# A change to a kernel

A Trainium2 kernel in raw Bass. Each change is traced through the code before it is run; then its result is given, and at the end why.

## The inputs

The reference program's inputs, by name, type and shape:

~~~text
x: float32 [8, 512, 512]
ctx_1024: float32 [8, 77, 512]
cond_1024: float32 [8, 512]
mask_BxS2_bf1: bool [8, 77]
mask_SxS_bk0: bool [512, 512]
L0_xcond_Wq: float32 [512, 512]
L0_xcond_bq: float32 [512]
L0_xcond_Wkv: float32 [512, 1024]
L0_xcond_bkv: float32 [1024]
L0_xcond_Wp: float32 [512, 512]
L0_xcond_bp: float32 [512]
L0_xcond_Wss_q: float32 [512, 1024]
L0_xcond_bss_q: float32 [1024]
L0_xcond_Wss_kv: float32 [512, 1024]
L0_xcond_bss_kv: float32 [1024]
L1_xcond_adaLN_W: float32 [512, 4608]
L1_xcond_adaLN_b: float32 [4608]
L1_xcond_norm1_w: float32 [512]
L1_xcond_qkv_W: float32 [512, 1536]
L1_xcond_attn_out_W: float32 [512, 512]
L1_xcond_normc_w: float32 [512]
L1_xcond_cq_W: float32 [512, 512]
L1_xcond_ck_W: float32 [512, 512]
L1_xcond_cv_W: float32 [512, 512]
L1_xcond_co_W: float32 [512, 512]
L1_xcond_norm2_w: float32 [512]
L1_xcond_mlp_W1: float32 [512, 2048]
L1_xcond_mlp_b1: float32 [2048]
L1_xcond_mlp_W2: float32 [2048, 512]
L1_xcond_mlp_b2: float32 [512]
~~~

## The kernel

This version passes the check below. Parts that the changes do not touch are left out, as marked.

~~~python
from contextlib import ExitStack
import numpy as np
import concourse.bass as bass
from concourse import mybir
F32 = mybir.dt.float32
F32R = mybir.dt.float32r
BF16 = mybir.dt.bfloat16
U8 = mybir.dt.uint8
ALU = mybir.AluOpType
ACT = mybir.ActivationFunctionType
AX_X = mybir.AxisListType.X
P = 128
B = 8
S = 512
D = 512
L = 77
NH = 16
HD = D // NH
KC = D // P
TT = S // P
HG = P // HD
NG = NH // HG
GL = HG * L
FF = 4 * D
NF = FF // P
EPS = 1e-5
SCALE = float(HD) ** -0.5
BIG = float(np.finfo(np.float32).max)
# ... lines 29 to 34 stand in the diff
        self.per, self.unit, self.base = per, unit, per if base is None else base
    @property
    def credit(self):
        return self.base * self.unit
    def at(self, b, k):
        return (b * self.per + (self.base + k)) * self.unit
PASSED = {}
def wait_apart(eng, sem, value):
    eng.wait_ge(sem, value)
    eng.sem_inc(PASSED[eng.engine], 1)
def one(ap3):
# ... lines 46 to 54 stand in the diff
    pass
def prologue(nc, k):
    with ExitStack() as ctx:
        def sb(name, shape, dt=F32):
            return ctx.enter_context(nc.sbuf_tensor("p_" + name, shape, dt))
        def ps(name):
            return ctx.enter_context(nc.psum_tensor("p_ps_" + name, [P, 512], F32))
        used = []
        def sem(name):
            used.append(ctx.enter_context(nc.semaphore("p_" + name)))
            return used[-1]
        cond = sb("cond", [B, 2, D])
        cond_t = sb("cond_t", [P, 2, KC, 32])
        bias_rows = sb("bias_rows", [P, 4, D])
        mod_rows = sb("mod_rows", [P, 4, D])
        mod_cols = sb("mod_cols", [P, 4, KC, P])
# ... lines 71 to 76 left out
        ctx_raw = sb("ctx_raw", [L, B, D])
        ctx_n = ring[4]
        ctx_nn = sb("ctx_nn", [L, B, D])
        ctx_t = sb("ctx_t", [P, 2, KC, B * L])
        stats = sb("stats", [L, B, 6])
# ... lines 82 to 87 left out
        keys = [sb(f"keys{n}", [P, 4 * L]) for n in range(2)]
        vals = [sb(f"vals{n}", [P, D]) for n in range(2)]
# ... lines 90 to 104 left out
        for w, bias, n, src in (("L0_xcond_Wss_q", "L0_xcond_bss_q", 2, 0), ("L0_xcond_Wss_kv", "L0_xcond_bss_kv", 2, 0),
                                ("L1_xcond_adaLN_W", "L1_xcond_adaLN_b", 9, 1)):
# ... lines 107 to 111 left out
        def _(sp):
            sp.dma_start(cond[:, 1, :], k.ins["cond_1024"]).then_inc(cond_in, 16)
            for n in range(8):
                w, _, c0, _ = blocks[n]
# ... lines 116 to 138 left out
            for layer in range(2):
                for m in range(KC):
                    for half in range(2):
                        sp.wait_ge(k_evac, n + 1)
                        sp.dma_start(k.keys[layer][4 * half:4 * half + 4, m].rearrange("b p t -> p b t"),
                                     keys[n % 2][:, :].rearrange("p (b t) -> p b t", b=4)).then_inc(k_out[n % 2], 16)
# ... lines 145 to 188 left out
        def _(dve):
# ... lines 190 to 233 left out
            for n in range(2 * len(vtiles)):
# ... lines 235 to 238 left out
                if n < len(vtiles):
                    dve.tensor_tensor(vals[n % 2][0:tn, :], acc[2 + n % 2][0:tn, :], bv_rows[0:tn, :], ALU.add).then_inc(v_evac, 1)
                else:
                    dve.tensor_copy(vals[n % 2][0:tn, :], acc[2 + n % 2][0:tn, :]).then_inc(v_evac, 1)
        @block.tensor
        def _(pe):
# ... lines 245 to 249 left out
            last.then_inc(cond_tp, 1)
            pe.wait_ge(cond_td, 1)
            for q in range(4):
# ... lines 253 to 255 left out
                for c in range(KC):
                    for n in mine:
                        r = 32 * (n % 4)
                        last = pe.matmul(acc[q][r:r + 32, :], cond_t[:, blocks[n][3], c, :], ring[n % 8][:, c, :],
                                         start=c == 0, stop=c == KC - 1)
                last.then_inc(rows_mm, 1)
            for q in range(4):
                n = P if q < 3 else 32
                pe.wait_ge(rows_done, q + 1)
                for c in range(KC):
                    last = pe.transpose(tp[q][:, c * P:c * P + n], mod_rows[0:n, q, c * P:(c + 1) * P], k.ident[0:n, 0:n])
                last.then_inc(cols_tp, 1)
            for n in range(16):
                src = ctx_raw if n < 8 else ctx_nn
                c, half = n % 8 // 2, n % 2
# ... lines 271 to 279 left out
                for j in range(4):
                    last = pe.transpose(tp[n % 4][:, j * L:(j + 1) * L], src[:, 4 * half + j, c * P:(c + 1) * P], k.ident[0:L, 0:L])
                last.then_inc(ctx_tp, 1)
# ... lines 283 to 285 left out
            for layer in range(2):
# ... lines 287 to 290 left out
                for i in range(8):
                    n, m, half = layer * 8 + i, i // 2, i % 2
                    if n >= 2:
                        pe.wait_ge(k_evac, n - 1)
                    for c in range(KC):
                        last = pe.matmul(acc[n % 2][:, 0:4 * L], wk[:, c, m * P:(m + 1) * P],
                                         ctx_t[:, 1 - layer, c, 4 * L * half:4 * L * half + 4 * L], start=c == 0, stop=c == KC - 1)
                    last.then_inc(k_mm, 1)
                for t, (t0, tn) in enumerate(vtiles):
                    n = layer * len(vtiles) + t
                    if n >= 2:
                        pe.wait_ge(v_evac, n - 1)
                    for c in range(KC):
                        w = wkv[:, c, D:2 * D] if layer == 0 else cv[:, c, :]
                        last = pe.matmul(acc[2 + n % 2][0:tn, :], ctx_t[:, 1 - layer, c, t0:t0 + tn], w, start=c == 0, stop=c == KC - 1)
                    last.then_inc(v_mm, 1)
        engines.close()
        with nc.Block() as tidy:
            @tidy.sync
            def _(sp):
                for s in used:
                    sp.sem_clear(s)
class Norm:
    def __init__(self, nc, ctx, tag):
        def count(name, per, unit=1):
            return Count(nc, ctx, f"{tag}_{name}", per, unit)
        self.x_in = count("x_in", 1, 16)
        self.stats_done = count("stats_done", TT)
        self.mean_var = count("mean_var", TT)
        self.var_eps_done = count("var_eps_done", 1)
        self.rstd_done = count("rstd_done", 1)
        self.normed = count("normed", TT)
# ... lines 323 to 333 stand in the diff
    wait_apart(pool, nm.mean_var.sem, nm.mean_var.at(n, TT))
    pool.tensor_scalar(bf["var_eps"][:, :], bf["mv"][:, :, 1], EPS, None, ALU.add).then_inc(nm.var_eps_done.sem, 1)
    pool.wait_ge(nm.var_eps_done.sem, nm.var_eps_done.at(n, 1))
    pool.tensor_tensor(bf["rstd"][:, :], bf["var_eps"][:, :], neg_half[:, :], ALU.pow).then_inc(nm.rstd_done.sem, 1)
def norm_apply(dve, nm, bf, n):
    dve.wait_ge(nm.rstd_done.sem, nm.rstd_done.at(n, 1))
    for t in range(TT):
        dve.tensor_scalar(bf["x"][:, t, :], bf["x"][:, t, :], bf["mv"][:, t, 0:1], bf["rstd"][:, t:t + 1],
                          ALU.subtract, ALU.mult).then_inc(nm.normed.sem, 1)
def norm_buffers(sb):
    return {"x": sb("x", [P, TT, D]), "stats": sb("stats", [P, TT, 6]), "mv": sb("mv", [P, TT, 2]),
            "rstd": sb("rstd", [P, TT]), "var_eps": sb("var_eps", [P, TT]), "mod": sb("mod", [P, 2, KC, 1])}
def mod_copy(dve, nm, bf, mod, b, n, used, used_at):
    dve.wait_ge(used.sem, used_at)
    dve.tensor_copy(bf["mod"][:, :, :, :], mod[:, :, :, bass.ds(b, 1)]).then_inc(nm.mod_done.sem, 1)
def split(dve, nm, n, c, full, high, low):
    dve.tensor_copy(high, full).then_inc(nm.high.sem, 1)
    dve.wait_ge(nm.high.sem, nm.high.at(n, c + 1))
    dve.tensor_tensor(low, full, high.bitcast(F32), ALU.subtract).then_inc(nm.low.sem, 1)
class Weights:
# ... lines 354 to 360 left out
        for n, (src, _, _, _) in enumerate(chunks):
# ... lines 362 to 364 left out
    def high(self, act, chunks):
        for n, (_, high, _, scale) in enumerate(chunks):
            act.wait_ge(self.chunk_in[n % 4], 16 * (n // 4 + 1))
            if scale != 1.0:
                act.mul(self.stage[:, n % 4, :], self.stage[:, n % 4, :], scale).then_inc(self.scaled, 1)
                act.wait_ge(self.scaled, 1 + sum(c[3] != 1.0 for c in chunks[:n]))
            act.copy(high, self.stage[:, n % 4, :]).then_inc(self.high_done, 1)
    def low(self, dve, chunks):
        for n, (_, high, low, _) in enumerate(chunks):
            dve.wait_ge(self.high_done, n + 1)
            dve.tensor_tensor(low, self.stage[:, n % 4, :], high.bitcast(F32), ALU.subtract).then_inc(self.low_done, 1)
def weight_chunks(w, cols, high, low, scale=1.0):
    return [(w[c * P:(c + 1) * P, cols], high[:, c, :], low[:, c, :], scale) for c in range(KC)]
class CrossCounts:
    def __init__(self, nc, ctx):
        def count(name, per, unit=1):
            return Count(nc, ctx, f"x_{name}", per, unit)
        self.norm = Norm(nc, ctx, "x")
        self.keys_in = count("keys_in", HG, 16)
        self.vals_in = count("vals_in", 1, 16)
        self.gate_in = count("gate_in", 1, 16)
        self.res_in = count("res_in", 1, 16)
        self.dense_mm = count("dense_mm", 8)
        self.dense_out = count("dense_out", 8)
        self.scored = count("scored", 16)
        self.masked = count("masked", 16)
        self.row_max = count("row_max", 16)
        self.shifted = count("shifted", 16)
        self.exped = count("exped", 16)
        self.summed = count("summed", 16)
        self.inverted = count("inverted", 16)
        self.probs = count("probs", 16)
        self.turned = count("turned", 16)
        self.turned_out = count("turned_out", 16)
        self.attended = count("attended", NG)
        self.att_high = count("att_high", NG)
        self.att_low = count("att_low", NG)
        self.projected = count("projected", TT)
        self.gated = count("gated", TT)
        self.added = count("added", TT)
        self.stored = Count(nc, ctx, "x_stored", 1, 16, base=0)
def cross_phase(nc, k, c, layer, src, dst):
    with ExitStack() as ctx:
        def sb(name, shape, dt=F32):
            return ctx.enter_context(nc.sbuf_tensor(f"x{layer}_" + name, shape, dt))
        def ps(name):
            return ctx.enter_context(nc.psum_tensor(f"x{layer}_ps_" + name, [P, 512], F32))
        off = layer * B
        nm = c.norm
        if layer == 0:
            wq, wo, mod, gate_op = "L0_xcond_Wq", "L0_xcond_Wp", k.mod[0], ALU.add
        else:
            wq, wo, mod, gate_op = "L1_xcond_cq_W", "L1_xcond_co_W", k.mod[2], ALU.mult
# ... lines 418 to 433 stand in the diff
        bq = sb("bq", [P, KC])
        mask = sb("mask", [P, L])
        if layer == 1:
            mask_u8, ctx_mask = sb("mask_u8", [P, B * L], U8), sb("ctx_mask", [P, B * L])
        dense, score_ps, turn_ps = [ps(f"dense{n}") for n in range(2)], [ps(f"score{n}") for n in range(2)], [ps(f"turn{n}") for n in range(2)]
        att_ps, out_ps = ps("att"), ps("out")
        wt = Weights(nc, ctx, f"x{layer}", res)
        bq_in, keys_zeroed, mask_done = (ctx.enter_context(nc.semaphore(f"x{layer}_{x}")) for x in ("bq_in", "keys_zeroed", "mask_done"))
        mask_in = bq_in
        chunks = weight_chunks(k.ins[wq], slice(0, D), wqh, wql) + weight_chunks(k.ins[wo], slice(0, D), woh, wol)
        def heads4(ap):
            return ap.rearrange("p (h t) -> p h t", h=HG)
# ... lines 446 to 479 stand in the diff
                sp.sem_inc(nm.x_in.sem, nm.x_in.credit)
                for q in (c.keys_in, c.vals_in, c.gate_in, c.res_in):
                    sp.sem_inc(q.sem, q.credit)
# ... lines 483 to 493 stand in the diff
                wait_apart(sp, c.attended.sem, c.attended.at(b + off, 0))
                sp.dma_start(vals[:, :], k.vals[layer][bass.ds(b * L, L), :]).then_inc(c.vals_in.sem, 16)
            def load_res(b, first=False):
                if layer == 1:
                    wait_apart(sp, c.gated.sem, c.gated.at(b + off, 0))
                    sp.dma_start(gate[:, :], k.gates[1][bass.ds(b, 1), :].rearrange("o n -> (o n)").partition_broadcast(P)).then_inc(c.gate_in.sem, 16)
                if not (layer == 0 and first):
                    wait_apart(sp, c.stored.sem, c.stored.at(b + off, 0))
                sp.dma_start(res[:, :, :], row(src, b)).then_inc(c.res_in.sem, 16)
            load_x(0)
            wt.load(sp, chunks)
            if layer == 0:
                sp.dma_start(bq[:, :], k.ins["L0_xcond_bq"].rearrange("(c p) -> p c", p=P), allow_slow_non_contiguous=True).then_inc(bq_in, 16)
# ... lines 507 to 595 stand in the diff
                dve.sem_inc(c.masked.sem, c.masked.credit)
            wt.low(dve, chunks)
            if layer == 1:
# ... lines 599 to 618 stand in the diff
                    raw = out
# ... lines 620 to 714 stand in the diff
    with ExitStack() as ctx:
        def sb(name, shape, dt=F32):
            return ctx.enter_context(nc.sbuf_tensor("s_" + name, shape, dt))
        def ps(name):
            return ctx.enter_context(nc.psum_tensor("s_ps_" + name, [P, 512], F32))
        def count(name, per, unit=1, base=None):
            return Count(nc, ctx, "s_" + name, per, unit, base)
        mod = k.mod[1]
        nm = Norm(nc, ctx, "s")
        gate_in, res_in = count("gate_in", 1, 16), count("res_in", 1, 16)
        stored = count("stored", 1, 16, base=0)
        dense_mm = count("dense_mm", 16)
        act_dense = count("act_dense", 8)
        cos_done, shuffled = count("cos_done", 8), count("shuffled", 8)
        sin_done, roped = count("sin_done", 8), count("roped", 8)
        qk_high, qk_low = count("qk_high", 8), count("qk_low", 8)
        stack_in = [count(f"stack_in{w}", 12 * NG, 16) for w in range(2)]
        scored, masked, exped, inverted, probs_done = (count(x, 2 * HS) for x in ("scored", "masked", "exped", "inverted", "probs_done"))
        turned, turned_out = count("turned", 2 * HS), count("turned_out", 2 * HS)
        attended, att_out = count("attended", 2 * NG), count("att_out", 2 * NG)
        projected, gated_done, added = count("projected", TT), count("gated_done", TT), count("added", TT)
        mask_in, mask_done, rope_in, wo_in = (ctx.enter_context(nc.semaphore("s_" + x)) for x in ("mask_in", "mask_done", "rope_in", "wo_in"))
        bf = norm_buffers(sb)
        res = bf["x"]
        wh, wl = sb("wh", [P, KC, 3 * D], F32R), sb("wl", [P, KC, 3 * D], F32R)
        wo = sb("wo", [P, KC, D])
        full = sb("full", [P, 2, S])
        xh, xl = sb("xh", [P, KC, S], F32R), sb("xl", [P, KC, S], F32R)
        rope = sb("rope", [P, 2, S // 2])
        with_cos, swapped = sb("with_cos", [P, 2, S]), sb("swapped", [P, 2, S])
        parts = sb("parts", [P, 2, 2, S], F32R)
        stacks = [sb(f"stack{w}", [3 * HD, 2 * HG, S], F32R) for w in range(2)]
        vals = [sb(f"vals{n}", [P, TT, D]) for n in range(2)]
        mask_add = sb("mask_add", [P, TT, S], BF16)
        scores = sb("scores", [P, 2, S])
        low_score, sums, inv = sb("low_score", [P, PR]), sb("sums", [P, PR]), sb("inv", [P, PR])
        probs = sb("probs", [P, PR, S])
        probs_t = sb("probs_t", [P, HG, KC, S // 2])
        att = sb("att", [P, NG, S])
        gate, gated = sb("gate", [P, D]), sb("gated", [P, 2, D])
        mask_u8 = gated[:, 0, :].bitcast(U8).rearrange("p (t n) -> p t n", t=TT)
        dense, score_ps, turn_ps = [ps(f"dense{n}") for n in range(2)], [ps(f"score{n}") for n in range(2)], [ps(f"turn{n}") for n in range(2)]
        att_ps, out_ps = ps("att"), ps("out")
# ... lines 758 to 761 left out
        def schedule(eng, lag, head, tail, norm_in, norm_out, qk, value, project):
            def entry(b, par, before, after):
# ... lines 764 to 797 left out
        def nothing(*_):
            pass
# ... lines 800 to 806 left out
            def load_x(b):
                sp.dma_start(bf["x"][:, :, :], row(src, b)).then_inc(nm.x_in.sem, 16)
            def load_res(b):
                wait_apart(sp, gated_done.sem, gated_done.at(b, 0))
                sp.dma_start(gate[:, :], k.gates[0][bass.ds(b, 1), :].rearrange("o n -> (o n)").partition_broadcast(P)).then_inc(gate_in.sem, 16)
                sp.dma_start(res[:, :, :], row(src, b)).then_inc(res_in.sem, 16)
# ... lines 813 to 868 left out
            def project(b, t):
                if t == 0:
                    pool.wait_ge(res_in.sem, res_in.at(b, 1))
                pool.wait_ge(gated_done.sem, gated_done.at(b, t + 1))
                pool.tensor_tensor(res[:, t, :], res[:, t, :], gated[:, t % 2, :], ALU.add).then_inc(added.sem, 1)
                if t == TT - 1:
                    pool.wait_ge(added.sem, added.at(b, TT))
                    pool.dma_start(row(dst, b), res[:, :, :]).then_inc(stored.sem, 16)
# ... lines 877 to 886 left out
                    act.wait_ge(dense_mm.sem, dense_mm.at(b, dense_slot("norm", ch) + 1))
                    act.wait_ge(nm.low.sem, nm.low.at(b, ch - 1))
                    act.activation(full[:, ch % 2, :], dense[ch % 2][:, :], ACT.Identity, bias=bf["mod"][:, 1, ch, :],
                                   scale=bf["mod"][:, 0, ch, :]).then_inc(act_dense.sem, 1)
# ... lines 891 to 963 left out
            def project(b, t):
                if t == 0:
                    dve.wait_ge(gate_in.sem, gate_in.at(b, 1))
                dve.wait_ge(projected.sem, projected.at(b, t + 1))
                dve.wait_ge(added.sem, added.at(b, t - 1))
                dve.tensor_tensor(gated[:, t % 2, :], out_ps[:, :], gate[:, :], ALU.mult).then_inc(gated_done.sem, 1)
# ... lines 970 to 1034 left out
            def project(b, t):
                pe.wait_ge(att_out.sem, att_out.at(b, 2 * NG))
                pe.wait_ge(gated_done.sem, gated_done.at(b, t))
                for ch in range(KC):
                    last = pe.matmul(out_ps[:, :], att[:, ch, t * P:(t + 1) * P], wo[:, ch, :], start=ch == 0, stop=ch == KC - 1)
                last.then_inc(projected.sem, 1)
            schedule(pe, LAG, head, tail, nothing, norm_out, qk, value, project)
def mlp_phase(nc, k, src, dst):
    with ExitStack() as ctx:
        def sb(name, shape, dt=F32):
            return ctx.enter_context(nc.sbuf_tensor("m_" + name, shape, dt))
        def ps(name):
            return ctx.enter_context(nc.psum_tensor("m_ps_" + name, [P, 512], F32))
        def count(name, per, unit=1, base=None):
            return Count(nc, ctx, "m_" + name, per, unit, base)
        mod, mlag, ring = k.mod[3], 3, 4
        nm = Norm(nc, ctx, "m")
        gate_in, res_in, stored = count("gate_in", 1, 16), count("res_in", 1, 16), count("stored", 1, 16, base=0)
        norm_t, full_done = count("norm_t", KC), count("full_done", KC)
        hidden, gelu_done, h_high, h_low, summed = (count(x, NF) for x in ("hidden", "gelu_done", "h_high", "h_low", "summed"))
        bias_done, gated_done, biased, added = count("bias_done", 1), count("gated_done", TT), count("biased", TT), count("added", TT)
        b_in = ctx.enter_context(nc.semaphore("m_b_in"))
        bf = norm_buffers(sb)
        w1h, w1l = sb("w1h", [P, KC, FF], F32R), sb("w1l", [P, KC, FF], F32R)
        w2h, w2l = sb("w2h", [P, NF, D], F32R), sb("w2l", [P, NF, D], F32R)
        full = sb("full", [P, KC, S])
        xh, xl = sb("xh", [P, KC, S], F32R), sb("xl", [P, KC, S], F32R)
        hid = sb("hid", [P, 2, S])
        hh, hl = sb("hh", [P, ring, S], F32R), sb("hl", [P, ring, S], F32R)
        gate, gate_bias, b2 = sb("gate", [P, D]), sb("gate_bias", [P, D]), sb("b2", [P, D])
        gated = sb("gated", [P, 2, D])
        res = sb("res", [P, TT, D])
        b1 = sb("b1", [P, NF])
        hid_ps, norm_ps, out_ps = [ps(f"hid{n}") for n in range(2)], [ps(f"norm{n}") for n in range(2)], [ps(f"out{n}") for n in range(TT)]
# ... lines 1069 to 1073 left out
        def schedule(eng, norm_in, norm_t_, norm_split, up, down, finish):
            def entry(b, after):
                for f in range(NF):
                    up(b, f)
                    if f >= mlag:
                        down(b, f - mlag)
                    if after and f == 6:
                        norm_in(b + 1)
                    if after and f == 10:
                        norm_t_(b + 1)
                if after:
                    norm_split(b + 1)
                for f in range(NF - mlag, NF):
                    down(b, f)
                finish(b)
            norm_in(0)
            norm_t_(0)
            norm_split(0)
            with eng.Fori(0, B - 1) as b:
                entry(b, True)
            entry(B - 1, False)
        def nothing(*_):
            pass
# ... lines 1097 to 1101 left out
            def load_x(b):
                wait_apart(sp, full_done.sem, full_done.at(b, 0))
                sp.dma_start(bf["x"][:, :, :], row(src, b)).then_inc(nm.x_in.sem, 16)
            def load_res(b, first=False):
                wait_apart(sp, gated_done.sem, gated_done.at(b, 0))
                sp.dma_start(gate[:, :], k.gates[2][bass.ds(b, 1), :].rearrange("o n -> (o n)").partition_broadcast(P)).then_inc(gate_in.sem, 16)
                if not first:
                    wait_apart(sp, stored.sem, stored.at(b, 0))
                sp.dma_start(res[:, :, :], row(src, b)).then_inc(res_in.sem, 16)
# ... lines 1111 to 1125 left out
            def finish(b):
                pool.wait_ge(res_in.sem, res_in.at(b, 1))
                for t in range(TT):
                    pool.wait_ge(biased.sem, biased.at(b, t + 1))
                    pool.tensor_tensor(res[:, t, :], res[:, t, :], gated[:, t % 2, :], ALU.add).then_inc(added.sem, 1)
                pool.wait_ge(added.sem, added.at(b, TT))
                pool.dma_start(row(dst, b), res[:, :, :]).then_inc(stored.sem, 16)
# ... lines 1133 to 1146 left out
                                   scale=bf["mod"][:, 0, ch, :]).then_inc(full_done.sem, 1)
# ... lines 1148 to 1173 left out
            def finish(b):
                dve.wait_ge(gate_in.sem, gate_in.at(b, 1))
                dve.tensor_tensor(gate_bias[:, :], gate[:, :], b2[:, :], ALU.mult).then_inc(bias_done.sem, 1)
                dve.wait_ge(bias_done.sem, bias_done.at(b, 1))
                dve.wait_ge(summed.sem, summed.at(b, NF))
                for t in range(TT):
                    dve.wait_ge(added.sem, added.at(b, t - 1))
                    dve.tensor_tensor(gated[:, t % 2, :], out_ps[t][:, :], gate[:, :], ALU.mult).then_inc(gated_done.sem, 1)
                    dve.wait_ge(gated_done.sem, gated_done.at(b, t + 1))
                    dve.tensor_tensor(gated[:, t % 2, :], gated[:, t % 2, :], gate_bias[:, :], ALU.add).then_inc(biased.sem, 1)
# ... lines 1184 to 1225 left out
        k.keys = nc.dram_tensor("ctx_keys", (2, B, NG, P, L), F32).ap()
        k.vals = nc.dram_tensor("ctx_vals", (2, B * L, D), F32).ap()
# ... lines 1228 to 1230 left out
        k.ident = ctx.enter_context(nc.sbuf_tensor("ident", [P, P], F32))
        k.neg_half = ctx.enter_context(nc.sbuf_tensor("neg_half", [P, TT], F32))
        k.mod = [ctx.enter_context(nc.sbuf_tensor(f"mod{n}", [P, 2, KC, B], F32)) for n in range(4)]
# ... lines 1234 to 1256 left out
~~~

## The check

Each version is built for the chip and then run in the instruction-level simulator with its race detector on. The run must end, and the outputs must be finite and agree with the reference within bounds. A version can fail by a data race, a semaphore race, a deadlock, NaN or inf, wrong values, a read of memory that it has not written, or a refusal by the build. The simulator fills memory that was never written with NaN and refuses most reads of bytes that still belong to an earlier tile.

## Change 1, to the kernel above

~~~diff
--- before.py
+++ after.py
@@ -29,6 +29,13 @@
 BIG16 = 3.3895313892515355e38
 LAG = 3
 PR = 8
+STEPS = NG * TT
+TURN_LAG = HG + 1
+ATTEND_LAG = TURN_LAG + HG
+PROJECT_AT = 6
+QUERY_AT = 8
+NORM_TURN = 3
+NORM_STAGES = NORM_TURN + KC // 2
 class Count:
     def __init__(self, nc, ctx, name, per, unit=1, base=None):
         self.sem = ctx.enter_context(nc.semaphore(name))
@@ -46,9 +53,11 @@
     return ap3.rearrange("o p d -> (o p) d")
 def row(x, b):
     return one(x[bass.ds(b, 1)]).rearrange("(t p) d -> p t d", p=P)
-def split_matmul(pe, out, lhs, rhs):
+def split_matmul(pe, out, lhs, rhs, part=0, parts=1):
     terms = [(a, c) for (ah, al), (ch, cl) in zip(lhs, rhs) for a, c in ((ah, ch), (ah, cl), (al, ch))]
-    for n, (a, c) in enumerate(terms):
+    size = len(terms) // parts
+    for n in range(part * size, part * size + size):
+        a, c = terms[n]
         last = pe.matmul(out, a, c, start=n == 0, stop=n == len(terms) - 1)
     return last
 class Kernel:
@@ -323,11 +332,13 @@
         self.mod_done = count("mod_done", 1)
         self.high = count("high", KC)
         self.low = count("low", KC)
-def norm_stats(dve, nm, bf, n):
+def norm_chunks(i):
+    return range(2 * (i - NORM_TURN), 2 * (i - NORM_TURN) + 2) if i >= NORM_TURN else ()
+def norm_stats(dve, nm, bf, n, tiles=range(TT)):
     dve.wait_ge(nm.x_in.sem, nm.x_in.at(n, 1))
-    for t in range(TT):
+    for t in tiles:
         dve.bn_stats(bf["stats"][:, t, :], bf["x"][:, t, :]).then_inc(nm.stats_done.sem, 1)
-    for t in range(TT):
+    for t in tiles:
         wait_apart(dve, nm.stats_done.sem, nm.stats_done.at(n, t + 1))
         dve.bn_aggr(bf["mv"][:, t, :], bf["stats"][:, t, :]).then_inc(nm.mean_var.sem, 1)
 def norm_rstd(pool, nm, bf, n, neg_half):
@@ -418,16 +429,16 @@
         bf = norm_buffers(sb)
         wqh, wql = sb("wqh", [P, KC, D], F32R), sb("wql", [P, KC, D], F32R)
         woh, wol = sb("woh", [P, KC, D], F32R), sb("wol", [P, KC, D], F32R)
-        full = sb("full", [P, 2, S])
+        full = sb("full", [P, KC, S])
         xh, xl = sb("xh", [P, KC, S], F32R), sb("xl", [P, KC, S], F32R)
-        queries = sb("queries", [P, NG, S])
-        keys = sb("keys", [P, NG, GL])
+        queries = [sb(f"queries{n}", [P, NG, S]) for n in range(2)]
+        keys = [sb(f"keys{n}", [P, NG, GL]) for n in range(2)]
         vals = sb("vals", [L, D])
-        scores = sb("scores", [P, 2, GL])
-        mx, sums, inv = sb("mx", [P, 2, HG]), sb("sums", [P, 4, HG]), sb("inv", [P, 4, HG])
-        probs = sb("probs", [P, 8, GL])
-        probs_t = sb("probs_t", [L, HG, S])
-        ah, al = sb("ah", [P, NG, S], F32R), sb("al", [P, NG, S], F32R)
+        scores = sb("scores", [P, 4, GL])
+        mx, sums, inv = sb("mx", [P, 2, HG]), sb("sums", [P, STEPS, HG]), sb("inv", [P, STEPS, HG])
+        probs = sb("probs", [P, STEPS, GL])
+        probs_t = [sb(f"probs_t{n}", [L, HG, S]) for n in range(2)]
+        ah, al = [sb(f"ah{n}", [P, NG, S], F32R) for n in range(2)], [sb(f"al{n}", [P, NG, S], F32R) for n in range(2)]
         gate = sb("gate", [P, D])
         gated = sb("gated", [P, 2, D])
         res = sb("res", [P, TT, D])
@@ -446,34 +457,45 @@
         def per_head(ap):
             return ap.unsqueeze(2).broadcast_to([P, HG, L])
         block = ctx.enter_context(nc.Block())
-        def run(norm, query, attend, finish):
-            def entry(b, before, after):
-                attend(b, 0, None)
-                if before:
-                    attend(b - 1, None, NG - 1)
-                if after:
-                    norm(b + 1)
-                if before:
-                    finish(b - 1)
-                for g in range(1, NG):
-                    attend(b, g, None)
-                    attend(b, None, g - 1)
-                    if after:
-                        query(b + 1, g - 1)
-                if after:
-                    query(b + 1, NG - 1)
-            return entry
-        def schedule(eng, norm, query, attend, finish):
-            entry = run(norm, query, attend, finish)
-            norm(0)
+        def schedule(eng, score, turn, query, attend, norm, project):
+            def entry(b, par, before, after):
+                for n in range(STEPS):
+                    score(b, n, par)
+                    if n >= TURN_LAG:
+                        turn(b, n - TURN_LAG)
+                    elif before:
+                        turn(b - 1, n - TURN_LAG + STEPS)
+                    if after and n >= QUERY_AT:
+                        query(b + 1, (n - QUERY_AT) // 2, (n - QUERY_AT) % 2, 1 - par)
+                    g, rest = divmod(n - ATTEND_LAG, HG)
+                    if rest == 0 and g >= 0:
+                        attend(b, g, par)
+                    elif rest == 0 and before:
+                        attend(b - 1, g + NG, 1 - par)
+                    if after and n < NORM_STAGES:
+                        norm(b + 1, n)
+                    if before and 0 <= n - PROJECT_AT < 2 * TT:
+                        project(b - 1, (n - PROJECT_AT) // 2, (n - PROJECT_AT) % 2, 1 - par)
+            for n in range(NORM_STAGES):
+                norm(0, n)
             for m in range(NG):
-                query(0, m)
-            entry(0, False, True)
-            with eng.Fori(1, B - 1) as b:
-                entry(b, True, True)
-            entry(B - 1, True, False)
-            attend(B - 1, None, NG - 1)
-            finish(B - 1)
+                query(0, m, 0, 0)
+                query(0, m, 1, 0)
+            entry(0, 0, False, True)
+            with eng.Fori(0, B // 2 - 1) as j:
+                entry(j * 2 + 1, 1, True, True)
+                entry(j * 2 + 2, 0, True, True)
+            entry(B - 1, 1, True, False)
+            for h in range(NH - TURN_LAG, NH):
+                turn(B - 1, h)
+                if h % HG == ATTEND_LAG % HG:
+                    attend(B - 1, h // HG - 1, 1)
+            attend(B - 1, NG - 1, 1)
+            for t in range(TT):
+                project(B - 1, t, 0, 1)
+                project(B - 1, t, 1, 1)
+        def nothing(*_):
+            pass
         @block.sync
         def _(sp):
             if layer == 0:
@@ -483,11 +505,11 @@
             def load_x(b):
                 wait_apart(sp, c.dense_out.sem, c.dense_out.at(b + off, KC - 8))
                 sp.dma_start(bf["x"][:, :, :], row(src, b)).then_inc(nm.x_in.sem, 16)
-            def load_keys(b):
-                wait_apart(sp, c.scored.sem, c.scored.at(b + off, 0))
+            def load_keys(b, par):
+                wait_apart(sp, c.scored.sem, c.scored.at(b + off, HG - STEPS))
                 for r in range(HG):
                     rows = slice(HD * r, HD * r + HD)
-                    sp.dma_start(keys[rows, :, r * L:(r + 1) * L],
+                    sp.dma_start(keys[par][rows, :, r * L:(r + 1) * L],
                                  k.keys[layer][bass.ds(b, 1)].rearrange("o g p t -> (o p) g t")[rows]
                                  ).then_inc(c.keys_in.sem, 16)
             def load_vals(b):
@@ -507,89 +529,99 @@
                 sp.dma_start(gate[:, :], k.ins["L0_xcond_bp"].partition_broadcast(P)).then_inc(c.gate_in.sem, 16)
             else:
                 sp.dma_start(mask_u8[:, :], k.ins["mask_BxS2_bf1"].rearrange("b s -> (b s)").partition_broadcast(P)).then_inc(mask_in, 16)
-            sp.wait_ge(keys_zeroed, 1)
-            load_keys(0)
+            sp.wait_ge(keys_zeroed, 2)
+            load_keys(0, 0)
             load_vals(0)
             load_x(1)
             sp.wait_ge(wt.low_done, len(chunks))
             load_res(0, first=True)
-            load_keys(1)
-            load_vals(1)
-            with sp.Fori(2, B) as b:
-                load_x(b)
-                load_res(b - 1)
-                load_keys(b)
-                load_vals(b)
+            load_keys(1, 1)
+            with sp.Fori(0, B // 2 - 1) as j:
+                for i in range(2):
+                    b = j * 2 + 1 + i
+                    load_vals(b)
+                    load_x(b + 1)
+                    load_res(b)
+                    load_keys(b + 1, i)
+            load_vals(B - 1)
             load_res(B - 1)
         @block.gpsimd
         def _(pool):
-            pool.memset(keys[:, :, :], 0.0).then_inc(keys_zeroed, 1)
+            for n in range(2):
+                pool.memset(keys[n][:, :, :], 0.0).then_inc(keys_zeroed, 1)
             if layer == 0:
                 for q in (nm.var_eps_done, nm.rstd_done, c.probs, c.added):
                     pool.sem_inc(q.sem, q.credit)
-            def norm(b):
-                norm_rstd(pool, nm, bf, b + off, k.neg_half)
-            def attend(b, g, gv):
-                if g is None:
+            def norm(b, i):
+                if i == 1:
+                    norm_rstd(pool, nm, bf, b + off, k.neg_half)
+            def normalise(b, n):
+                pool.wait_ge(c.inverted.sem, c.inverted.at(b + off, n + 1))
+                pool.tensor_tensor(heads4(probs[:, n, :]), heads4(probs[:, n, :]), per_head(inv[:, n, :]), ALU.mult).then_inc(c.probs.sem, 1)
+            def score(b, n, par):
+                if n:
+                    normalise(b, n - 1)
+                if n == STEPS - 1:
+                    normalise(b, n)
+            def project(b, t, half, par):
+                if half == 0:
                     return
-                for n in range(4 * g, 4 * g + 4):
-                    slot = probs[:, g % 2 * 4 + n % 4, :]
-                    pool.wait_ge(c.inverted.sem, c.inverted.at(b + off, n + 1))
-                    pool.tensor_tensor(heads4(slot), heads4(slot), per_head(inv[:, n % 4, :]), ALU.mult).then_inc(c.probs.sem, 1)
-            def finish(b):
-                pool.wait_ge(c.res_in.sem, c.res_in.at(b + off, 1))
-                for t in range(TT):
-                    pool.wait_ge(c.gated.sem, c.gated.at(b + off, t + 1))
-                    pool.tensor_tensor(res[:, t, :], res[:, t, :], gated[:, t % 2, :], ALU.add).then_inc(c.added.sem, 1)
-                pool.wait_ge(c.added.sem, c.added.at(b + off, TT))
-                pool.dma_start(row(dst, b), res[:, :, :]).then_inc(c.stored.sem, 16)
-            schedule(pool, norm, lambda b, m: None, attend, finish)
+                if t == 0:
+                    pool.wait_ge(c.res_in.sem, c.res_in.at(b + off, 1))
+                pool.wait_ge(c.gated.sem, c.gated.at(b + off, t + 1))
+                pool.tensor_tensor(res[:, t, :], res[:, t, :], gated[:, t % 2, :], ALU.add).then_inc(c.added.sem, 1)
+                if t == TT - 1:
+                    pool.wait_ge(c.added.sem, c.added.at(b + off, TT))
+                    pool.dma_start(row(dst, b), res[:, :, :]).then_inc(c.stored.sem, 16)
+            schedule(pool, score, nothing, nothing, nothing, norm, project)
             pool.wait_ge(c.stored.sem, c.stored.at(B - 1 + off, 1))
         @block.scalar
         def _(act):
             if layer == 0:
-                for q in (c.dense_out, c.exped, c.turned_out, c.att_high):
+                for q in (c.dense_out, nm.high, c.exped, c.turned_out, c.att_high):
                     act.sem_inc(q.sem, q.credit)
             wt.high(act, chunks)
             if layer == 0:
                 act.wait_ge(bq_in, 16)
-            def norm(b):
+            def norm(b, i):
                 n = b + off
-                act.wait_ge(nm.mod_done.sem, nm.mod_done.at(n, 1))
-                for ch in range(KC):
+                if i == NORM_TURN:
+                    act.wait_ge(nm.mod_done.sem, nm.mod_done.at(n, 1))
+                for ch in norm_chunks(i):
                     act.wait_ge(c.dense_mm.sem, c.dense_mm.at(n, ch + 1))
-                    act.wait_ge(nm.low.sem, nm.low.at(n, ch - 1))
-                    act.activation(full[:, ch % 2, :], dense[ch % 2][:, :], ACT.Identity, bias=bf["mod"][:, 1, ch, :],
+                    act.wait_ge(nm.low.sem, nm.low.at(n, ch + 1 - KC))
+                    act.activation(full[:, ch, :], dense[ch % 2][:, :], ACT.Identity, bias=bf["mod"][:, 1, ch, :],
                                    scale=bf["mod"][:, 0, ch, :]).then_inc(c.dense_out.sem, 1)
-            def query(b, m):
-                n = b + off
-                act.wait_ge(c.dense_mm.sem, c.dense_mm.at(n, 5 + m))
-                act.wait_ge(c.scored.sem, c.scored.at(n, 4 * m + 4 - 16))
+                    act.wait_ge(c.dense_out.sem, c.dense_out.at(n, ch + 1))
+                    act.copy(xh[:, ch, :], full[:, ch, :]).then_inc(nm.high.sem, 1)
+            def query(b, m, half, par):
+                if half == 0:
+                    return
+                act.wait_ge(c.dense_mm.sem, c.dense_mm.at(b + off, 5 + m))
                 if layer == 0:
-                    act.activation(queries[:, m, :], dense[m % 2][:, :], ACT.Identity, bias=bq[:, m:m + 1]).then_inc(c.dense_out.sem, 1)
+                    act.activation(queries[par][:, m, :], dense[m % 2][:, :], ACT.Identity, bias=bq[:, m:m + 1]).then_inc(c.dense_out.sem, 1)
                 else:
-                    act.copy(queries[:, m, :], dense[m % 2][:, :]).then_inc(c.dense_out.sem, 1)
-            def attend(b, g, gv):
+                    act.copy(queries[par][:, m, :], dense[m % 2][:, :]).then_inc(c.dense_out.sem, 1)
+            def score(b, n, par):
                 n0 = b + off
-                if g is not None:
-                    act.wait_ge(c.turned.sem, c.turned.at(n0, 4 * (g - 1)))
-                    for n in range(4 * g, 4 * g + 4):
-                        act.wait_ge(c.shifted.sem, c.shifted.at(n0, n + 1))
-                        act.activation(probs[:, g % 2 * 4 + n % 4, :], scores[:, n % 2, :], ACT.Exp, scale=SCALE).then_inc(c.exped.sem, 1)
-                else:
-                    act.wait_ge(c.attended.sem, c.attended.at(n0, gv))
-                    for r in range(HG):
-                        h = HG * gv + r
-                        act.wait_ge(c.turned.sem, c.turned.at(n0, h + 1))
-                        act.copy(probs_t[:, r, :], turn_ps[h % 2][0:L, :]).then_inc(c.turned_out.sem, 1)
-                    act.wait_ge(c.attended.sem, c.attended.at(n0, gv + 1))
-                    act.wait_ge(c.projected.sem, c.projected.at(n0, 0))
-                    act.copy(ah[:, gv, :], att_ps[:, :]).then_inc(c.att_high.sem, 1)
-            schedule(act, norm, query, attend, lambda b: None)
+                if n % HG == 0:
+                    act.wait_ge(c.turned.sem, c.turned.at(n0, n + HG - STEPS))
+                act.wait_ge(c.shifted.sem, c.shifted.at(n0, n + 1))
+                act.activation(probs[:, n, :], scores[:, n % 4, :], ACT.Exp, scale=SCALE).then_inc(c.exped.sem, 1)
+            def turn(b, h):
+                n0 = b + off
+                if h % HG == 0:
+                    act.wait_ge(c.attended.sem, c.attended.at(n0, h // HG - 1))
+                act.wait_ge(c.turned.sem, c.turned.at(n0, h + 1))
+                act.copy(probs_t[h // HG % 2][:, h % HG, :], turn_ps[h % 2][0:L, :]).then_inc(c.turned_out.sem, 1)
+            def attend(b, g, par):
+                act.wait_ge(c.attended.sem, c.attended.at(b + off, g + 1))
+                act.copy(ah[par][:, g, :], att_ps[:, :]).then_inc(c.att_high.sem, 1)
+            schedule(act, score, turn, query, attend, norm, nothing)
         @block.vector
         def _(dve):
             if layer == 0:
-                for q in (nm.stats_done, nm.mean_var, nm.normed, nm.mod_done, nm.high, nm.low, c.row_max, c.shifted, c.summed,
+                for q in (nm.stats_done, nm.mean_var, nm.normed, nm.mod_done, nm.low, c.row_max, c.shifted, c.summed,
                           c.inverted, c.att_low, c.gated):
                     dve.sem_inc(q.sem, q.credit)
             else:
@@ -599,20 +631,33 @@
                 dve.wait_ge(mask_in, 16)
                 dve.tensor_scalar(ctx_mask[:, :], mask_u8[:, :], BIG, -BIG, ALU.mult, ALU.add).then_inc(mask_done, 1)
                 dve.wait_ge(mask_done, 1)
-            def norm(b):
+            def norm(b, i):
                 n = b + off
-                norm_stats(dve, nm, bf, n)
-                mod_copy(dve, nm, bf, mod, b, n, c.dense_out, c.dense_out.at(n, KC - 8))
-                norm_apply(dve, nm, bf, n)
-                dve.wait_ge(c.dense_mm.sem, c.dense_mm.at(n, 0))
-                for ch in range(KC):
-                    dve.wait_ge(c.dense_out.sem, c.dense_out.at(n, ch + 1))
-                    split(dve, nm, n, ch, full[:, ch % 2, :], xh[:, ch, :], xl[:, ch, :])
-            def shift(b, n):
+                if i < 2:
+                    norm_stats(dve, nm, bf, n, (2 * i, 2 * i + 1))
+                if i == 1:
+                    mod_copy(dve, nm, bf, mod, b, n, c.dense_out, c.dense_out.at(n, KC - 8))
+                if i == 2:
+                    norm_apply(dve, nm, bf, n)
+                for ch in norm_chunks(i):
+                    dve.wait_ge(nm.high.sem, nm.high.at(n, ch + 1))
+                    dve.tensor_tensor(xl[:, ch, :], full[:, ch, :], xh[:, ch, :].bitcast(F32), ALU.subtract).then_inc(nm.low.sem, 1)
+            def invert(b, n):
                 n0 = b + off
-                raw, out = heads4(score_ps[n % 2][:, 0:GL]), heads4(scores[:, n % 2, :])
+                dve.wait_ge(c.exped.sem, c.exped.at(n0, n + 1))
+                dve.tensor_reduce(sums[:, n, :], heads4(probs[:, n, :]), AX_X, ALU.add).then_inc(c.summed.sem, 1)
+                dve.wait_ge(c.summed.sem, c.summed.at(n0, n + 1))
+                dve.wait_ge(c.probs.sem, c.probs.at(n0, n + 1 - STEPS))
+                dve.reciprocal(inv[:, n, :], sums[:, n, :]).then_inc(c.inverted.sem, 1)
+            def score(b, n, par):
+                n0 = b + off
+                if n == 0 and layer == 1:
+                    dve.wait_ge(c.masked.sem, c.masked.at(b, 0))
+                    dve.tensor_copy(mask[:, :], ctx_mask[:, bass.ds(b * L, L)]).then_inc(mask_done, 1)
+                    dve.wait_ge(mask_done, b + 2)
+                raw, out = heads4(score_ps[n % 2][:, 0:GL]), heads4(scores[:, n % 4, :])
                 dve.wait_ge(c.scored.sem, c.scored.at(n0, n + 1))
-                dve.wait_ge(c.exped.sem, c.exped.at(n0, n - 1))
+                dve.wait_ge(c.exped.sem, c.exped.at(n0, n - 3))
                 if layer == 1:
                     dve.tensor_tensor(out, raw, mask[:, :].unsqueeze(1).broadcast_to([P, HG, L]), ALU.add).then_inc(c.masked.sem, 1)
                     dve.wait_ge(c.masked.sem, c.masked.at(b, n + 1))
@@ -620,95 +665,88 @@
                 dve.tensor_reduce(mx[:, n % 2, :], raw, AX_X, ALU.max).then_inc(c.row_max.sem, 1)
                 dve.wait_ge(c.row_max.sem, c.row_max.at(n0, n + 1))
                 dve.tensor_tensor(out, raw, per_head(mx[:, n % 2, :]), ALU.subtract).then_inc(c.shifted.sem, 1)
-            def invert(b, n):
+                if n:
+                    invert(b, n - 1)
+                if n == STEPS - 1:
+                    invert(b, n)
+            def attend(b, g, par):
+                dve.wait_ge(c.att_high.sem, c.att_high.at(b + off, g + 1))
+                dve.tensor_tensor(al[par][:, g, :], att_ps[:, :], ah[par][:, g, :].bitcast(F32), ALU.subtract).then_inc(c.att_low.sem, 1)
+            def project(b, t, half, par):
                 n0 = b + off
-                dve.wait_ge(c.exped.sem, c.exped.at(n0, n + 1))
-                dve.tensor_reduce(sums[:, n % 4, :], heads4(probs[:, n // 4 % 2 * 4 + n % 4, :]), AX_X, ALU.add).then_inc(c.summed.sem, 1)
-                dve.wait_ge(c.summed.sem, c.summed.at(n0, n + 1))
-                dve.wait_ge(c.probs.sem, c.probs.at(n0, n - 3))
-                dve.reciprocal(inv[:, n % 4, :], sums[:, n % 4, :]).then_inc(c.inverted.sem, 1)
-            def attend(b, g, gv):
-                n0 = b + off
-                if g is not None:
-                    if g == 0 and layer == 1:
-                        dve.wait_ge(c.masked.sem, c.masked.at(b, 0))
-                        dve.tensor_copy(mask[:, :], ctx_mask[:, bass.ds(b * L, L)]).then_inc(mask_done, 1)
-                        dve.wait_ge(mask_done, b + 2)
-                    for n in range(4 * g, 4 * g + 4):
-                        shift(b, n)
-                        if n > 4 * g:
-                            invert(b, n - 1)
-                    invert(b, 4 * g + 3)
-                else:
-                    dve.wait_ge(c.att_high.sem, c.att_high.at(n0, gv + 1))
-                    dve.tensor_tensor(al[:, gv, :], att_ps[:, :], ah[:, gv, :].bitcast(F32), ALU.subtract).then_inc(c.att_low.sem, 1)
-            def finish(b):
-                n0 = b + off
-                if layer == 0:
-                    dve.wait_ge(c.gate_in.sem, c.gate_in.at(0, 1))
-                else:
-                    dve.wait_ge(c.gate_in.sem, c.gate_in.at(b + 1, 1))
-                for t in range(TT):
-                    dve.wait_ge(c.projected.sem, c.projected.at(n0, t + 1))
-                    dve.wait_ge(c.added.sem, c.added.at(n0, t - 1))
-                    dve.tensor_tensor(gated[:, t % 2, :], out_ps[:, :], gate[:, :], gate_op).then_inc(c.gated.sem, 1)
-            schedule(dve, norm, lambda b, m: None, attend, finish)
+                if half == 0:
+                    return
+                if t == 0:
+                    dve.wait_ge(c.gate_in.sem, c.gate_in.at(0, 1) if layer == 0 else c.gate_in.at(b + 1, 1))
+                dve.wait_ge(c.projected.sem, c.projected.at(n0, t + 1))
+                dve.wait_ge(c.added.sem, c.added.at(n0, t - 1))
+                dve.tensor_tensor(gated[:, t % 2, :], out_ps[:, :], gate[:, :], gate_op).then_inc(c.gated.sem, 1)
+            schedule(dve, score, nothing, nothing, attend, norm, project)
         @block.tensor
         def _(pe):
             if layer == 0:
                 for q in (c.dense_mm, c.scored, c.turned, c.attended, c.projected):
                     pe.sem_inc(q.sem, q.credit)
             pe.wait_ge(wt.low_done, len(chunks))
-            def norm(b):
+            def norm(b, i):
                 n = b + off
-                pe.wait_ge(nm.normed.sem, nm.normed.at(n, TT))
-                for ch in range(KC):
+                if i == NORM_TURN:
+                    pe.wait_ge(nm.normed.sem, nm.normed.at(n, TT))
+                for ch in norm_chunks(i):
                     pe.wait_ge(c.dense_out.sem, c.dense_out.at(n, ch - 1))
                     for t in range(TT):
                         last = pe.transpose(dense[ch % 2][:, t * P:(t + 1) * P], bf["x"][:, t, ch * P:(ch + 1) * P], k.ident[:, :])
                     last.then_inc(c.dense_mm.sem, 1)
-            def query(b, m):
+            def query(b, m, half, par):
                 n = b + off
-                pe.wait_ge(nm.low.sem, nm.low.at(n, KC))
-                pe.wait_ge(c.dense_out.sem, c.dense_out.at(n, 4 + m - 1))
-                split_matmul(pe, dense[m % 2][:, :], [(wqh[:, ch, m * P:(m + 1) * P], wql[:, ch, m * P:(m + 1) * P]) for ch in range(KC)],
-                             [(xh[:, ch, :], xl[:, ch, :]) for ch in range(KC)]).then_inc(c.dense_mm.sem, 1)
-            def attend(b, g, gv):
+                if m == 0 and half == 0:
+                    pe.wait_ge(nm.low.sem, nm.low.at(n, KC))
+                if half == 0:
+                    pe.wait_ge(c.dense_out.sem, c.dense_out.at(n, 4 + m - 1))
+                last = split_matmul(pe, dense[m % 2][:, :], [(wqh[:, ch, m * P:(m + 1) * P], wql[:, ch, m * P:(m + 1) * P]) for ch in range(KC)],
+                                    [(xh[:, ch, :], xl[:, ch, :]) for ch in range(KC)], half, 2)
+                if half:
+                    last.then_inc(c.dense_mm.sem, 1)
+            def score(b, n, par):
+                n0, g, t = b + off, n // HG, n % HG
+                if n == 0:
+                    pe.wait_ge(c.keys_in.sem, c.keys_in.at(n0, HG))
+                if t == 0:
+                    pe.wait_ge(c.dense_out.sem, c.dense_out.at(n0, 5 + g))
+                freed, fn = (c.shifted, n0) if layer == 0 else (c.masked, b)
+                pe.wait_ge(freed.sem, freed.at(fn, n - 1))
+                pe.matmul(score_ps[n % 2][:, 0:GL], queries[par][:, g, t * P:(t + 1) * P], keys[par][:, g, :],
+                          start=True, stop=True).then_inc(c.scored.sem, 1)
+            def turn(b, h):
+                n0, g, r = b + off, h // HG, h % HG
+                if r == 0:
+                    pe.wait_ge(c.probs.sem, c.probs.at(n0, 4 * g + 4))
+                pe.wait_ge(c.turned_out.sem, c.turned_out.at(n0, h - 1))
+                for t in range(TT):
+                    last = pe.transpose(turn_ps[h % 2][0:L, t * P:(t + 1) * P], probs[:, 4 * g + t, r * L:(r + 1) * L], k.ident[:, :])
+                last.then_inc(c.turned.sem, 1)
+            def attend(b, g, par):
                 n0 = b + off
-                if g is not None:
-                    pe.wait_ge(c.dense_out.sem, c.dense_out.at(n0, 5 + g))
-                    pe.wait_ge(c.keys_in.sem, c.keys_in.at(n0, HG))
-                    freed, fn = (c.shifted, n0) if layer == 0 else (c.masked, b)
-                    for n in range(4 * g, 4 * g + 4):
-                        pe.wait_ge(freed.sem, freed.at(fn, n - 1))
-                        t = n % 4
-                        pe.matmul(score_ps[n % 2][:, 0:GL], queries[:, g, t * P:(t + 1) * P], keys[:, g, :],
-                                  start=True, stop=True).then_inc(c.scored.sem, 1)
-                else:
-                    pe.wait_ge(c.probs.sem, c.probs.at(n0, 4 * gv + 4))
-                    for r in range(HG):
-                        h = HG * gv + r
-                        pe.wait_ge(c.turned_out.sem, c.turned_out.at(n0, h - 1))
-                        for t in range(TT):
-                            last = pe.transpose(turn_ps[h % 2][0:L, t * P:(t + 1) * P],
-                                                probs[:, gv % 2 * 4 + t, r * L:(r + 1) * L], k.ident[:, :])
-                        last.then_inc(c.turned.sem, 1)
-                    pe.wait_ge(c.turned_out.sem, c.turned_out.at(n0, HG * gv + HG))
+                if g == 0:
                     pe.wait_ge(c.vals_in.sem, c.vals_in.at(n0, 1))
-                    pe.wait_ge(c.att_low.sem, c.att_low.at(n0, gv))
-                    for r in range(HG):
-                        h = HG * gv + r
-                        last = pe.matmul(att_ps[HD * r:HD * r + HD, :], vals[:, h * HD:(h + 1) * HD], probs_t[:, r, :],
-                                         start=True, stop=True)
-                    last.then_inc(c.attended.sem, 1)
-            def finish(b):
+                pe.wait_ge(c.turned_out.sem, c.turned_out.at(n0, HG * g + HG))
+                pe.wait_ge(c.att_low.sem, c.att_low.at(n0, g))
+                for r in range(HG):
+                    h = HG * g + r
+                    last = pe.matmul(att_ps[HD * r:HD * r + HD, :], vals[:, h * HD:(h + 1) * HD], probs_t[g % 2][:, r, :],
+                                     start=True, stop=True)
+                last.then_inc(c.attended.sem, 1)
+            def project(b, t, half, par):
                 n0 = b + off
-                pe.wait_ge(c.att_low.sem, c.att_low.at(n0, NG))
-                for t in range(TT):
+                if t == 0 and half == 0:
+                    pe.wait_ge(c.att_low.sem, c.att_low.at(n0, NG))
+                if half == 0:
                     pe.wait_ge(c.gated.sem, c.gated.at(n0, t))
-                    split_matmul(pe, out_ps[:, :], [(ah[:, ch, t * P:(t + 1) * P], al[:, ch, t * P:(t + 1) * P]) for ch in range(KC)],
-                                 [(woh[:, ch, :], wol[:, ch, :]) for ch in range(KC)]).then_inc(c.projected.sem, 1)
-            schedule(pe, norm, query, attend, finish)
+                last = split_matmul(pe, out_ps[:, :], [(ah[par][:, ch, t * P:(t + 1) * P], al[par][:, ch, t * P:(t + 1) * P]) for ch in range(KC)],
+                                    [(woh[:, ch, :], wol[:, ch, :]) for ch in range(KC)], half, 2)
+                if half:
+                    last.then_inc(c.projected.sem, 1)
+            schedule(pe, score, turn, query, attend, norm, project)
 HS = NG * 2 * HG
 ROT = [(d + HD // 2) % HD for d in range(HD)]
 def self_phase(nc, k, src, dst):
~~~

### Trace

**1. The diff, hunk by hunk.**
- Constants: STEPS=16, TURN_LAG=5, ATTEND_LAG=9, PROJECT_AT=6, QUERY_AT=8, NORM_TURN=3, NORM_STAGES=5.
- `split_matmul` gains `part, parts`.
- `norm_stats` gains `tiles`; `norm_chunks(3)`=0,1 and `norm_chunks(4)`=2,3.
- Buffers: `full` has 4 slots; `queries`, `keys`, `probs_t`, `ah`, `al` are doubled; `scores` has 4 slots, `probs`/`sums`/`inv` 16.
- `schedule` becomes 16 steps per batch, with a parity.
- SP: `load_keys(b, par)` waits `scored.at(b, -12)`; load order changes to vals, x, res, keys.
- Pool: two memsets; `normalise` runs one step late; `project` replaces `finish`.
- ACT: writes `xh` itself and owns the `nm.high` credit; the `projected` wait goes.
- DVE: norm in stages, `invert` one step late, `project` in the half-1 steps.
- PE: query and project in halves; turn and attend lagged.

**2. Space.** Bytes per partition in the cross phase: norm buffers 8384, weights 32768, full 8192, xh/xl 16384, queries 16384, keys 9856, vals 2048, scores 4928, mx/sums/inv 544, probs 19712, probs_t 16384, ah/al 32768, gate/gated/res 14336, bq and masks 3404, the kernel-wide tensors about 1552. The total is about 187,600 against roughly 212,992. It fits. PSUM still has 2+2+2+1+1 = 8 banks.

**3. Split matmuls.** There are 12 terms, and 2 parts give 6 each. Part 0 has start at n=0, part 1 has stop at n=11. Between the halves, PE writes `score_ps`, `turn_ps`, `att_ps` and the other of `dense` and `out_ps`, each in its own bank. The Trainium skill's PSUM page says `first_mm` clears only the bank it writes, so the open group in `dense` or `out_ps` keeps its bits.

**4. Is `xh` overwritten by ACT while the queries of the previous batch still read it?** ACT writes `xh` for b+1 at n=3 of entry b. In the earlier entry it waited `dense_mm.at(b, 8)` inside `query(b, 3, 1)`, which covers all query matmuls of b. The DVE reader of `full` and `xh` is covered by `nm.low.at(n, ch + 1 - KC)`. Closed.

**5. Is `ah[par]` safe without the removed `projected` wait?** The last reader is project(b-2). PE's project(b-1, 0) at n=6 of entry b waits `gated.at(b-1, 0)`, and DVE gave that only after `projected` of b-2. PE's attend(b, 0) comes at n=9, and ACT writes after `attended`. The order holds.

**6. `probs` and `probs_t` slots.** ACT at n%4==0 waits `turned.at(n0, n - 12)`: for n=8 that is 12 heads of b-1, exactly those that read probs[0..11]. `probs_t[0]` for turn(b, 0) waits `attended.at(b, -1)`, so group 2 of b-1 is done. Both match.

**7. `keys_in`.** Can DMAs of b+1 meet the wait for b? `load_keys(b+1)` waits for 4 scores of b, and PE passed `keys_in` before the first of them. No.

**8. First trip, entry(0, 0, False, True).** DVE at n=0 runs score(0,0), then norm(1, 0), which waits `x_in.at(1, 1)` = (1+1+1)*16 = 48. The credit is 16 and loads of x(0) and x(1) give 32 more. SP issues `load_x(1)` before its loop; its wait, `dense_out.at(1, -4)`, needs the four norm evacuations of batch 0, which the prologue of `schedule` makes. So this is met. SP then passes `low_done`, `load_res(0)`, and `load_keys(1, 1)`, whose wait `scored.at(1, -12)` = 16+16-12 = 20 comes with PE's fourth score. PE leaves entry 0 having issued turn(0, 0..10), attend(0, 0) at n=9 and attend(0, 1) at n=13.

**9. Which load serves the next norm?** In entry(1, 1, True, True), j=0, the line `if after and n < NORM_STAGES: norm(b + 1, n)` gives norm(2, 0) at n=0. On DVE it is `norm_stats`, whose first line is `dve.wait_ge(nm.x_in.sem, nm.x_in.at(n, 1))`: (2+1+1)*16 = 64. So far the semaphore can hold only 48. The missing 16 is `load_x(2)`.

SP's loop, j=0, i=0, b=1, runs `load_vals(b)` and only then `load_x(b + 1)`. `load_vals(1)` begins with `wait_apart(sp, c.attended.sem, c.attended.at(b + off, 0))`, a blocking `wait_ge` in SP's stream: at(1, 0) = 4+4 = 8, the credit 4 and all four groups of batch 0.

**10. When does PE reach attend(0, 3)?** `divmod(n - 9, 4)` has rest 0 at n=1 (group -2, so attend(0, 2)) and at n=5 (group -1, so attend(0, 3)). PE in entry 1:
- n=0: score(1,0) needs `shifted.at(1, -1)`; met. turn(0, 11).
- n=1: score(1,1) needs all of batch 0 shifted; met. turn(0, 12), then attend(0, 2), which takes `attended` to 4+3 = 7.
- n=2: score(1,2) needs `shifted.at(1, 1)`, from DVE's score(1,0), which precedes norm(2,0) on DVE. Met. turn(0, 13).
- n=3: score(1,3) needs `shifted.at(1, 2)`, from DVE's score(1,1).

DVE's score(1,1) lies at n=1, after norm(2, 0) at n=0. DVE stands in the `x_in` wait and cannot reach it.

**11. The cycle.** DVE waits `x_in` ≥ 64 for `load_x(2)`. SP waits `attended` ≥ 8 before issuing it. PE would give the eighth count at n=5, but stands at n=3 on `shifted.at(1, 2)`. That count comes from DVE. Can another engine supply any of them? `x_in` is raised only by its credit and `load_x`, `attended` only by PE, `shifted` only by DVE. The later loads in SP's body are behind the same wait. No timing opens it: these are in-order streams with fixed waits.

**12. Remaining places.** The tail runs turn(7, 11..15), with attend(7, 2) after h=13 and attend(7, 3) last; the counts fit. Parity in `load_keys(b + 1, i)` gives b+1=2 slot 0 and b+1=3 slot 1, matching the entries. The `PASSED` increments have no bearing on the blocking waits. Engines and memories of the new operands are legal: ACT copies to F32R as it does in `Weights.high`, and Pool touches SBUF only.

**13. Weighing.** No race or build fault shows before entry 1 of layer 0. The cycle of step 11 is met on every schedule in the second batch of the first cross phase. The forecast is a deadlock: SP in `load_vals(1)`, DVE in `norm_stats` for batch 2, PE in score(1,3).

Verdict before the run: it deadlocks (chance of passing: 3 in 100).

### Result

The version deadlocked.

~~~text
DeadlockException: Deadlock detected!
simulate(): machine quiescent with 13 timeline(s) still parked — deadlock:
  Core 0: DVE waits for SP, SP waits for PE, PE waits for DVE.
  The program has branches, so an instruction said to be still to come may never run.
  Core 0: DVE is stuck at I-2200 (BNStats, kernel.py:340): x_x_in (Sem146) is 48 and must be >= 64. SP I-834 (DMACopy, kernel.py:507) would add 16, but comes 6 instructions after I-814, where SP is stuck; 5 more instructions would add to it.
  Core 0: SP is stuck at I-814 (EventSemaphore, just before kernel.py:517): x_attended (Sem171) is 7 and must be >= 8. PE I-3341 (Matmult, kernel.py:736) adds 1 on each pass of its loop, and PE is stuck in that loop at I-3354; 29 more instructions would add to it.
  Core 0: PE is stuck at I-3354 (Matmult, kernel.py:718): x_shifted (Sem164) is 33 and must be >= 34. DVE I-2194 (TensorTensor, kernel.py:667) adds 1 on each pass of its loop, and DVE is stuck in that loop a
~~~

## Trying a fix

Step 11 found this cycle. DVE lacks `load_x(2)` (`x_x_in` 48 of 64), SP stands in `load_vals(1)` (`x_attended` 7 of 8), and PE lacks `x_shifted` 34. A repair can issue x(b+1) before SP's `attended` wait; moving that one load keeps the new schedule.

~~~diff
--- before.py
+++ after.py
@@ -540,6 +540,6 @@
                 for i in range(2):
                     b = j * 2 + 1 + i
+                    load_x(b + 1)
                     load_vals(b)
-                    load_x(b + 1)
                     load_res(b)
                     load_keys(b + 1, i)
~~~

`load_x(b + 1)` waits only for the four norm evacuations of batch b, made in entry b-1, so DVE passes `norm_stats` and PE reaches the last attend. The later SP loads wait for work at n=5, n=13 and n=3 of entry b, before entry b+1 needs them. No buffer or count changes. The remaining risk is a race or a layer-1 fault that the early stop hid; the counts traced show none. Chance of passing: 88 in 100.

The patched version passed the check.

The run confirms that with `load_x(b + 1)` ahead of `load_vals(b)` both cross phases run to the end and no second fault appears; the patched version was not run on a chip. The patch cures the fault and adds no wait. It gives up only that the vals load is queued before the `x` load, and the 16-step schedule and doubled buffers stay. One sentence of the try is wrong for the vals: PE's `attend(b, 0, par)` waits for `load_vals(b)` at n=9 of entry b, not in entry b+1. It is still in order, because SP's wait for that load is met by attend(b-1, 3) at n=5 of the same entry.

## Why change 1 failed

The rule comes from the code: a `wait_ge` holds everything after it in that engine's stream, so a load must not stand behind a wait that is met only after the load's own data is used. Before the change, `entry` called `attend(b - 1, None, NG - 1)` ahead of `norm(b + 1)`, so `load_vals(1)` was released first. A chip would hang too, since these are the program's own semaphore waits and none can be met.

The trace in hindsight. The forecast was right, and by the real cause. Steps 9 to 11 decided it: they set SP's `load_vals(1)` before `load_x(2)` against PE's attend(0, 3) at n=5 and DVE's norm at n=0. The space total recomputes to 187,644 bytes, in line with step 2. The deadlock left open the closures of steps 4 to 6 on `xh`, `ah` and `probs`, because the run stopped in entry 1; the patched version keeps those lines and passed the check.

To carry over. When a schedule moves one batch's work into the next batch's steps, recheck the order of loads on the DMA-issuing engine: for each load's blocking wait, find the step that meets it, and see that no engine needs a load queued behind that wait in order for that step to be reached.
